# Rotary attention, residual layer norm, gated squared-ReLU feed-forward, layer norm

A Trainium2 kernel in raw Bass, and a series of changes to it. Each change is traced through the code, then its result is given.

The kernel projects q, k and v per 512-token block, rotates q and k, splits them into three bf16 parts and stores the parts in DRAM. For each of 32 heads the tensor engine forms scores, ScalarE takes the exponential and a second product with `v_aug` gives the context and the denominators. Beside this, two `ring_ps` slots carry row-maximum products, maxima transposes and context transposes to the vector engine, counted by `ring_filled` and `ring_freed`. The maxima are reduced from `tile_max`, cut into three bf16 parts by GpSimd and loaded into `q_stack`, so the score product already subtracts them. After the heads the engines run layer norm, the token-shifted feed-forward and a final norm over eight blocks, ordered by per-stage semaphores.

## The inputs

The reference program's inputs, by name, type and shape:

~~~text
L0_attn_hidden_states: float32 [2, 2048, 256]
L0_attn_Wq: float32 [256, 256]
L0_attn_bq: float32 [256]
L0_attn_Wk: float32 [256, 256]
L0_attn_bk: float32 [256]
L0_attn_Wv: float32 [256, 256]
L0_attn_bv: float32 [256]
L0_ffn_W_r: float32 [256, 256]
L0_ffn_W_k: float32 [256, 256]
L0_ffn_W_v: float32 [256, 256]
L0_ffn_mu_r: float32 [256]
L0_ffn_mu_k: float32 [256]
~~~

## The kernel

This version passes the check below.

~~~python
from contextlib import ExitStack
import numpy as np
import concourse.bass as bass
from concourse import mybir
F32 = mybir.dt.float32
BF16 = mybir.dt.bfloat16
ALU = mybir.AluOpType
ACT = mybir.ActivationFunctionType
AX = mybir.AxisListType
BATCH, SEQ, DIM = 2, 2048, 256
HEADS, HEAD_DIM = 16, 16
PAIRS = HEAD_DIM // 2
P = 128
CHUNKS = DIM // P
TOK = 512
BLOCKS = SEQ // TOK
TILES = SEQ // P
TPB = TOK // P
ALL_HEADS = BATCH * HEADS
PARTS = 3
Q_BANDS = [(0, 3), (1, 2), (2, 1)]
K_BANDS = [(0, 3), (0, 2), (0, 1)]
BANDS = sum(n for _, n in Q_BANDS)
ROWS = BANDS * HEAD_DIM
ROWS_M = ROWS + PARTS
VCOLS = 32
SCALE = float(HEAD_DIM) ** -0.5
EPS = 1e-5
DMA = 16
STACKS = 4
UNITS = TILES * BLOCKS
LOADS = len(Q_BANDS) + len(K_BANDS)
SCORE_CREDIT = 3
PV_CREDIT = 2
RING_CREDIT = 2
MAX_UNITS = 2 * TILES
RING_PER_HEAD = MAX_UNITS + 2
LEAD = 3
EARLY = 2 * LEAD
NEG_CYCLE = TILES - LEAD
CTX_CYCLE = 2
LOOPS = ALL_HEADS // STACKS - 1
EARLY_OUT = 6
REGION = 23 * 1024
def score_bank(n):
    if n == UNITS - 1:
        return 1, 2
    return n % 3, 2 if n == 1 else 3
def build(nc, x_tok, x_ch, w_qk, b_qk, w_v, b_v, w_rkv, mu, cos_t, sin_t, ident, ident_h, out):
    parts_d = nc.dram_tensor("qk_parts", (BATCH * P, 2, PARTS, 2, SEQ), BF16, kind="Internal").ap()
    with ExitStack() as ctx:
        def sb(name, shape, dt=F32):
            return ctx.enter_context(nc.sbuf_tensor(name, shape, dt))
        def pb(name, shape):
            return ctx.enter_context(nc.psum_tensor(name, shape, F32))
        def sem(name):
            return ctx.enter_context(nc.semaphore(name))
        v_all = sb("v_all", [P, ALL_HEADS, TILES, HEAD_DIM])
        ctx_all = sb("ctx_all", [P, ALL_HEADS, TILES, HEAD_DIM])
        id32 = sb("id32", [P, P])
        id16 = sb("id16", [P, P], BF16)
        q_stack = sb("q_stack", [P, STACKS, SEQ], BF16)
        k_stack = sb("k_stack", [P, STACKS, SEQ], BF16)
        v_aug = sb("v_aug", [P, 2, TILES, VCOLS])
        tile_max = sb("tile_max", [P, 2, TILES, 2])
        neg_max = sb("neg_max", [P, TILES])
        neg_rest = sb("neg_rest", [P, TILES])
        neg_cuts = sb("neg_cuts", [P, PARTS, TILES], BF16)
        zeros = sb("zeros", [P, TILES])
        neg_rows = sb("neg_rows", [P, P], BF16)
        recip = sb("recip", [P, TPB, BLOCKS])
        region = sb("region", [P, REGION])
        taken = [0]
        def cut(words, dt=F32):
            a = region[:, taken[0]:taken[0] + words]
            taken[0] += words
            return a if dt == F32 else a.bitcast(dt)
        w_qk_s = cut(CHUNKS * 4 * P).rearrange("p (c m) -> p c m", c=CHUNKS)
        w_v_s = cut(CHUNKS * DIM).rearrange("p (c n) -> p c n", c=CHUNKS)
        b_qk_s = cut(4)
        b_v_s = cut(DIM)
        cos_s = cut(SEQ)
        sin_s = cut(SEQ)
        x_blk = cut(2 * CHUNKS * TOK).rearrange("p (b c t) -> p b c t", b=2, c=CHUNKS)
        raw = cut(2 * 4 * TOK).rearrange("p (b i t) -> p b i t", b=2, i=4)
        e_cos, o_sin, o_cos, e_sin = (cut(2 * TOK).rearrange("p (s t) -> p s t", s=2) for _ in range(4))
        free = ctx_all[:, :, :, :].rearrange("p h t d -> p (h t d)").rearrange("p (w b e s t) -> p w b e s t", w=2, b=2, e=2, s=2)
        rot, rest = free[:, 0], free[:, 1]
        cuts = cut(2 * PARTS * 2 * TOK, BF16).rearrange("p (b e a s t) -> p b e a s t", b=2, e=2, a=PARTS, s=2)
        taken[0] = 0
        probs = cut(2 * BLOCKS * TOK).rearrange("p (g j t) -> p g j t", g=2, j=BLOCKS)
        ctx_turn = cut(TOK)
        w_rkv_s = cut(3 * CHUNKS * DIM).rearrange("p (w c n) -> p w c n", w=3, c=CHUNKS)
        mu_s = cut(2 * CHUNKS).rearrange("p (w c) -> p w c", w=2)
        mu_c = cut(2 * CHUNKS).rearrange("p (w c) -> p w c", w=2)
        stats = cut(BATCH * TILES * 6).rearrange("p (t s) -> p t s", s=6)
        moments = cut(BATCH * TILES * 2).rearrange("p (t s) -> p t s", s=2)
        std = cut(BATCH * TILES)
        rstd = cut(BATCH * TILES)
        eps_s = cut(1)
        taken[0] += 3
        early_end, taken[0] = taken[0], 0
        mixed = cut(2 * 2 * CHUNKS * TOK).rearrange("p (b w c t) -> p b w c t", b=2, w=2, c=CHUNKS)
        taken[0] = early_end
        y_ch = cut(2 * CHUNKS * (TOK + 4)).rearrange("p (b c t) -> p b c t", b=2, c=CHUNKS)
        prev_part = cut(2 * CHUNKS * TOK).rearrange("p (w c t) -> p w c t", w=2, c=CHUNKS)
        gated = cut(TPB * DIM).rearrange("p (t d) -> p t d", t=TPB)
        key_act = cut(2 * CHUNKS * TOK).rearrange("p (b c t) -> p b c t", b=2, c=CHUNKS)
        assert taken[0] <= REGION - BATCH * TILES * DIM
        taken[0] = REGION - BATCH * TILES * DIM
        z_all = cut(BATCH * TILES * DIM).rearrange("p (t b d) -> p t b d", b=BATCH, d=DIM)
        free = v_all[:, :, :, :].rearrange("p h t d -> p (h t d)")
        y_blk = free[:, 0:4 * TPB * DIM].rearrange("p (b t d) -> p b t d", b=4, t=TPB)
        gate = free[:, 4 * TPB * DIM:6 * TPB * DIM].rearrange("p (b t d) -> p b t d", b=2, t=TPB)
        relu = free[:, 6 * TPB * DIM:7 * TPB * DIM].rearrange("p (c t) -> p c t", c=CHUNKS)
        score_ps = [pb(f"score_ps{i}", [P, TOK]) for i in range(3)]
        ring_ps = [pb(f"ring_ps{i}", [P, 2 * TOK]) for i in range(2)]
        pv_ps = pb("pv_ps", [P, TOK])
        weights_in = sem("weights_in")
        x_in = [sem(f"x_in{i}") for i in range(2)]
        qk_ready = sem("qk_ready")
        v_ready = sem("v_ready")
        raw_ready = sem("raw_ready")
        v_stored = sem("v_stored")
        products = sem("products")
        pool_product = sem("pool_product")
        rot_ready = sem("rot_ready")
        high_ready = sem("high_ready")
        rest_ready = sem("rest_ready")
        mid_ready = sem("mid_ready")
        low_ready = sem("low_ready")
        parts_out = [sem(f"parts_out{i}") for i in range(2)]
        stack_in = [sem(f"stack_in{i}") for i in range(STACKS)]
        ones_set = sem("ones_set")
        neg_in = [sem(f"neg_in{i}") for i in range(STACKS)]
        scores_ready = sem("scores_ready")
        exps_done = sem("exps_done")
        pv_done = sem("pv_done")
        pv_copied = sem("pv_copied")
        v_aug_ready = sem("v_aug_ready")
        ring_filled = sem("ring_filled")
        ring_freed = sem("ring_freed")
        neg_ready = sem("neg_ready")
        neg_step = sem("neg_step")
        neg_cut = sem("neg_cut")
        recip_ready = sem("recip_ready")
        x_tok_in = sem("x_tok_in")
        z_ready = sem("z_ready")
        c_in = sem("c_in")
        c_small = sem("c_small")
        stat_step = sem("stat_step")
        moments_ready = sem("moments_ready")
        std_ready = sem("std_ready")
        rstd_ready = sem("rstd_ready")
        y_ready = sem("y_ready")
        y_turned = sem("y_turned")
        y_ch_ready = sem("y_ch_ready")
        edge_ready = sem("edge_ready")
        prev_ready = sem("prev_ready")
        mixed_ready = sem("mixed_ready")
        r_ready = sem("r_ready")
        k_ready = sem("k_ready")
        gate_ready = sem("gate_ready")
        relu_ready = sem("relu_ready")
        key_ready = sem("key_ready")
        kv_ready = sem("kv_ready")
        gated_ready = sem("gated_ready")
        z2_ready = sem("z2_ready")
        out_ready = sem("out_ready")
        out_done = sem("out_done")
        block = ctx.enter_context(nc.Block())
        A_GROUPS = BATCH * BLOCKS
        def after(eng, signal, count):
            if count > 0:
                eng.wait_ge(signal, count)
        def z_tile(tile):
            return z_all[:, tile % TILES, tile // TILES, :]
        def z_block(n):
            t = n % BLOCKS * TPB
            return z_all[:, t:t + TPB, n // BLOCKS, :]
        def period_ops(first=False, heads_after=2):
            for kt in range(TILES):
                ops = []
                if kt == CTX_CYCLE and not first:
                    ops.append(("ctx", -1, 0))
                for u in (2 * kt, 2 * kt + 1):
                    if u + EARLY < MAX_UNITS:
                        if heads_after >= 1:
                            ops.append(("max", 1, u + EARLY))
                            if u + EARLY == MAX_UNITS - 1:
                                ops.append(("cut", 1, 0))
                    elif heads_after >= 2:
                        ops.append(("max", 2, u + EARLY - MAX_UNITS))
                if kt == NEG_CYCLE and heads_after >= 1:
                    ops.append(("neg", 1, 0))
                yield ops
        OPENING = [("max", 0, u) for u in range(MAX_UNITS)] + [("cut", 0, 0)]
        OPENING += [("max", 1, 0), ("max", 1, 1), ("neg", 0, 0)] + [("max", 1, u) for u in range(2, EARLY)]
        def ring_len(ops):
            return sum(kind != "cut" for kind, _, _ in ops)
        def ring_base(h):
            if isinstance(h, int) and h == 0:
                return ring_len(OPENING)
            if isinstance(h, int) and h == ALL_HEADS - 1:
                return ring_base(h - 1) + RING_PER_HEAD - EARLY
            return ring_len(OPENING) + h * RING_PER_HEAD - 1
        def ctx_read(h):
            if isinstance(h, int) and h >= ALL_HEADS - 2:
                return RING_TOTAL - (ALL_HEADS - 1 - h)
            return ring_base(h + 1) + 2 * CTX_CYCLE + 1
        def neg_read(h):
            known = isinstance(h, int)
            at = [op for ops in period_ops(known and h == 0, min(2, ALL_HEADS - 1 - h) if known else 2)
                  for op in ops]
            return ring_base(h) + ring_len(at[:at.index(("neg", 1, 0)) + 1])
        RING_TOTAL = ring_base(ALL_HEADS - 1) + 2
        def head(i, l):
            return i * STACKS + 1 + l, (1 + l) % STACKS
        def use(i, l, ahead=0):
            return i + (1 + l + ahead) // STACKS + 1
        @block.sync
        def _(sp):
            def load_x(n):
                after(sp, v_ready, 2 * (n - 1))
                sp.dma_start(x_blk[:, n % 2], x_ch[:, :, n * TOK:(n + 1) * TOK].rearrange("c p t -> p c t"))\
                    .then_inc(x_in[n % 2], DMA)
            def store_parts(n):
                b, t = n // BLOCKS, n % BLOCKS
                sp.wait_ge(low_ready, n + 1)
                sp.dma_start(parts_d[b * P:(b + 1) * P, :, :, :, t * TOK:(t + 1) * TOK].rearrange(
                    "r e a s t -> r (e a s) t"), cuts[:, n % 2].rearrange("p e a s t -> p (e a s) t"))\
                    .then_inc(parts_out[n % 2], DMA)
            def load_stacks(h, buf):
                band = 0
                for a, reps in Q_BANDS:
                    src = parts_d[bass.ds(h * PAIRS, PAIRS), :, a, 0, :].rearrange("i e t -> (i e) t")
                    sp.dma_start(q_stack[band * HEAD_DIM:(band + reps) * HEAD_DIM, buf, :],
                                 src.unsqueeze(0).broadcast_to([reps, HEAD_DIM, SEQ])).then_inc(stack_in[buf], DMA)
                    band += reps
                band = 0
                for a, reps in K_BANDS:
                    src = parts_d[bass.ds(h * PAIRS, PAIRS), :, a:a + reps, 1, :]
                    sp.dma_start(k_stack[band * HEAD_DIM:(band + reps) * HEAD_DIM, buf, :],
                                 src.rearrange("i e a t -> a (i e) t")).then_inc(stack_in[buf], DMA)
                    band += reps
            def load_neg(reads, buf):
                sp.wait_ge(ring_freed, RING_CREDIT + reads)
                for a in range(PARTS):
                    sp.dma_start(q_stack[ROWS + a:ROWS + a + 1, buf, :],
                                 neg_rows[a * TILES:(a + 1) * TILES, :]).then_inc(neg_in[buf], DMA)
            load_x(0)
            load_x(1)
            load_x(2)
            for n in range(A_GROUPS):
                if n + 3 < A_GROUPS:
                    load_x(n + 3)
                store_parts(n)
                if n == BLOCKS + 1:
                    for i in range(2):
                        sp.wait_ge(parts_out[i], DMA * BLOCKS // 2)
                    for h in range(STACKS):
                        load_stacks(h, h)
            sp.wait_ge(v_stored, 2 * A_GROUPS)
            for i in range(2):
                sp.wait_ge(parts_out[i], DMA * A_GROUPS // 2)
            for b in range(BATCH):
                sp.dma_start(z_all[:, :, b, :], x_tok[b * SEQ:(b + 1) * SEQ, :].rearrange("(t p) d -> p t d", p=P))\
                    .then_inc(x_tok_in, DMA)
            sp.dma_start(w_rkv_s, w_rkv.rearrange("w (c p) n -> p w c n", p=P)).then_inc(c_in, DMA)
            sp.dma_start(mu_s, mu).then_inc(c_in, DMA)
            load_neg(ring_len(OPENING[:OPENING.index(("neg", 0, 0)) + 1]), 0)
            def period(i, l, refill=True, last=False):
                h, buf = head(i, l)
                if not last:
                    load_neg(neg_read(h), (buf + 1) % STACKS)
                if refill:
                    sp.wait_ge(scores_ready, (h + 1) * UNITS)
                    load_stacks(h + STACKS, buf)
            period(-1, STACKS - 1)
            with sp.Fori(0, LOOPS - 1) as i:
                for l in range(STACKS):
                    period(i, l)
            for n in range((LOOPS - 1) * STACKS, ALL_HEADS - 1):
                period(n // STACKS, n % STACKS, n + 1 + STACKS < ALL_HEADS, n + 1 == ALL_HEADS - 1)
            out_t = out.rearrange("(t p) d -> p t d", p=P)
            for g in range(A_GROUPS):
                sp.wait_ge(out_ready, (g + 1) * TPB)
                sp.dma_start(out_t[:, g * TPB:(g + 1) * TPB, :], z_block(g))\
                    .then_inc(out_done, DMA)
            sp.wait_ge(out_done, DMA * A_GROUPS)
        @block.tensor
        def _(pe):
            pe.sem_inc(pv_done, PV_CREDIT)
            pe.wait_ge(weights_in, 8 * DMA)
            for n in range(A_GROUPS):
                par = n % 2
                pe.wait_ge(x_in[par], (n // 2 + 1) * DMA)
                for i in range(4):
                    after(pe, raw_ready, 4 * (n - 1) + i + 1)
                    o = ring_ps[i // 2][:, (i % 2) * TOK:(i % 2 + 1) * TOK]
                    for c in range(CHUNKS):
                        mm = pe.matmul(o, w_qk_s[:, c, i * P:(i + 1) * P], x_blk[:, par, c, :],
                                       start=c == 0, stop=c == CHUNKS - 1)
                    mm.then_inc(qk_ready, 1)
                for half in range(2):
                    after(pe, v_stored, 2 * (n - 1) + half + 1)
                    for k in range(2):
                        lo = (2 * half + k) * P
                        for c in range(CHUNKS):
                            mm = pe.matmul(score_ps[half][:, k * DIM:(k + 1) * DIM],
                                           x_blk[:, par, c, lo:lo + P], w_v_s[:, c, :],
                                           start=c == 0, stop=c == CHUNKS - 1, skip_group_check=True)
                    mm.then_inc(v_ready, 1)
            def ring_op(kind, unit, k, buf):
                slot = ring_ps[slot_of[0]]
                slot_of[0] ^= 1
                pe.wait_ge(ring_freed, k + 1)
                if kind == "max":
                    qt, half = unit // 2, unit % 2
                    for c in range(2):
                        lo = (2 * half + c) * TOK
                        yield pe.matmul(slot[:, c * TOK:(c + 1) * TOK], q_stack[0:ROWS, buf, qt * P:(qt + 1) * P],
                                        k_stack[0:ROWS, buf, lo:lo + TOK], start=True, stop=True)
                elif kind == "neg":
                    yield neg_product(slot)
                else:
                    for c in range(TPB):
                        mm = pe.transpose(slot[:, c * P:(c + 1) * P], ctx_turn[:, c * P:(c + 1) * P], id32[:, :])
                    yield mm
            slot_of = [0]
            def neg_product(slot):
                return pe.matmul(slot[0:PARTS * TILES, 0:P], neg_cuts[:, :, :].rearrange("p a t -> p (a t)"), id16[:, :],
                                 start=True, stop=True)
            def pv(h, kt, buf2):
                for j in range(BLOCKS):
                    pe.wait_ge(exps_done, SCORE_CREDIT + h * UNITS + kt * BLOCKS + j + 1)
                    mm = pe.matmul(pv_ps[j * VCOLS:(j + 1) * VCOLS, :], v_aug[:, buf2, kt, :],
                                   probs[:, kt % 2, j, :], start=kt == 0, stop=kt == TILES - 1,
                                   skip_group_check=True)
                mm.then_inc(pv_done, 1)
            def ring_ops(ops, k, i, l):
                h, buf = head(i, l)
                for kind, ahead, unit in ops:
                    parity = (buf + ahead) % 2
                    if kind == "cut":
                        continue
                    if kind == "max" and unit == 0:
                        pe.wait_ge(stack_in[(buf + ahead) % STACKS], use(i, l, ahead) * LOADS * DMA)
                    if kind == "neg":
                        pe.wait_ge(neg_cut, h + ahead + 1)
                    if kind == "ctx":
                        pe.wait_ge(pv_copied, h + ahead + 1)
                    work = list_products(kind, unit, k, (buf + ahead) % STACKS)
                    for mm in work:
                        yield
                    k = k + 1
            def list_products(kind, unit, k, buf):
                left = {"max": 2, "neg": 1, "ctx": 1}[kind]
                for mm in ring_op(kind, unit, k, buf):
                    left -= 1
                    if not left:
                        mm.then_inc(ring_filled, 1)
                    yield mm
            def period(i, l, first=False, heads_after=2):
                h, buf = head(i, l)
                k = ring_base(h)
                pe.wait_ge(neg_in[buf], use(i, l) * PARTS * DMA)
                for kt, ops in enumerate(period_ops(first, heads_after)):
                    work = ring_ops(ops, k, i, l)
                    k = k + ring_len(ops)
                    for j in range(BLOCKS):
                        n = kt * BLOCKS + j
                        bank, back = score_bank(n)
                        pe.wait_ge(exps_done, SCORE_CREDIT + h * UNITS + n - back + 1)
                        pe.matmul(score_ps[bank][:, :], k_stack[0:ROWS_M, buf, kt * P:(kt + 1) * P],
                                  q_stack[0:ROWS_M, buf, j * TOK:(j + 1) * TOK],
                                  start=True, stop=True).then_inc(scores_ready, 1)
                        next(work, None)
                    for _ in work:
                        pass
                    if kt == 0:
                        if not first:
                            pv(h - 1, TILES - 1, (buf + 1) % 2)
                    else:
                        if kt == 1:
                            pe.wait_ge(v_aug_ready, h + 1)
                            if not first:
                                pe.wait_ge(pv_copied, h)
                        pv(h, kt - 1, buf % 2)
            pe.wait_ge(ones_set, 2)
            pe.wait_ge(raw_ready, 4 * A_GROUPS)
            pe.wait_ge(v_stored, 2 * A_GROUPS)
            for _ in ring_ops(OPENING, 0, -1, STACKS - 1):
                pass
            period(-1, STACKS - 1, first=True)
            with pe.Fori(0, LOOPS) as i:
                for l in range(STACKS):
                    period(i, l)
            for l in range(STACKS - 1):
                period(LOOPS, l, heads_after=STACKS - 2 - l)
            pv(ALL_HEADS - 1, TILES - 1, (ALL_HEADS - 1) % 2)
            for _ in ring_ops([("ctx", 0, 0)], RING_TOTAL - 1, LOOPS, STACKS - 2):
                pass
            def turn(n):
                pe.wait_ge(y_ready, n + 1)
                after(pe, y_ch_ready, n)
                for c in range(CHUNKS):
                    for q in range(TPB):
                        mm = pe.transpose(score_ps[c][:, q * P:(q + 1) * P],
                                          y_blk[:, n % 4, q, c * P:(c + 1) * P], id32[:, :])
                mm.then_inc(y_turned, 1)
            def value(n):
                pe.wait_ge(key_ready, n + 1)
                after(pe, gated_ready, n)
                for q in range(TPB):
                    for c in range(CHUNKS):
                        mm = pe.matmul(ring_ps[1][:, q * DIM:(q + 1) * DIM],
                                       key_act[:, n % 2, c, q * P:(q + 1) * P], w_rkv_s[:, 2, c, :],
                                       start=c == 0, stop=c == CHUNKS - 1, skip_group_check=True)
                mm.then_inc(kv_ready, 1)
            pe.wait_ge(c_in, 2 * DMA)
            pe.wait_ge(ring_freed, RING_CREDIT + RING_TOTAL)
            turn(0)
            for n in range(A_GROUPS):
                if n + 1 < A_GROUPS:
                    turn(n + 1)
                pe.wait_ge(mixed_ready, n + 1)
                after(pe, gate_ready, n)
                for q in range(TPB):
                    for c in range(CHUNKS):
                        mm = pe.matmul(ring_ps[0][:, q * DIM:(q + 1) * DIM], mixed[:, n % 2, 0, c, q * P:(q + 1) * P],
                                       w_rkv_s[:, 0, c, :], start=c == 0, stop=c == CHUNKS - 1,
                                       skip_group_check=True)
                mm.then_inc(r_ready, 1)
                if n:
                    value(n - 1)
                after(pe, relu_ready, n)
                for m, o in enumerate((score_ps[2], pv_ps)):
                    for c in range(CHUNKS):
                        mm = pe.matmul(o[:, :], w_rkv_s[:, 1, c, m * P:(m + 1) * P], mixed[:, n % 2, 1, c, :],
                                       start=c == 0, stop=c == CHUNKS - 1)
                mm.then_inc(k_ready, 1)
            value(A_GROUPS - 1)
        @block.scalar
        def _(act):
            n_in = 0
            for dst, src in ((w_qk_s, w_qk.rearrange("(c p) m -> p c m", p=P)),
                             (w_v_s, w_v.rearrange("(c p) n -> p c n", p=P)),
                             (b_qk_s, b_qk), (b_v_s, b_v.partition_broadcast(P)),
                             (cos_s, cos_t), (sin_s, sin_t), (id32[:, :], ident), (id16[:, :], ident_h)):
                act.dma_start(dst, src).then_inc(weights_in, DMA)
                n_in += 1
            assert n_in == 8
            act.wait_ge(weights_in, 8 * DMA)
            def take(n, i):
                act.wait_ge(qk_ready, 4 * n + i + 1)
                if i == 0:
                    after(act, rot_ready, n - 1)
                act.activation(raw[:, n % 2, i, :], ring_ps[i // 2][:, (i % 2) * TOK:(i % 2 + 1) * TOK],
                               ACT.Identity, bias=b_qk_s[:, i:i + 1]).then_inc(raw_ready, 1)
            def cut_high(n):
                act.wait_ge(rot_ready, n + 1)
                after(act, parts_out[n % 2], n // 2 * DMA)
                act.activation(cuts[:, n % 2, :, 0], rot[:, n % 2], ACT.Copy).then_inc(high_ready, 1)
            def cut_mid(n):
                act.wait_ge(rest_ready, n + 1)
                act.activation(cuts[:, n % 2, :, 1], rest[:, n % 2], ACT.Copy).then_inc(mid_ready, 1)
            for n in range(A_GROUPS + 2):
                for i in range(4):
                    if i == 2 and 1 <= n <= A_GROUPS:
                        cut_high(n - 1)
                    if i == 3 and n >= 2:
                        cut_mid(n - 2)
                    if n < A_GROUPS:
                        take(n, i)
            act.sem_inc(exps_done, SCORE_CREDIT)
            def period(i, l, first=False):
                h, _ = head(i, l)
                for kt in range(TILES):
                    if kt == 1 and not first:
                        copy_pv(h)
                    act.wait_ge(pv_done, h * TILES + kt + 1)
                    for j in range(BLOCKS):
                        n = kt * BLOCKS + j
                        act.wait_ge(scores_ready, h * UNITS + n + 1)
                        act.activation(probs[:, kt % 2, j, :], score_ps[score_bank(n)[0]][:, :], ACT.Exp,
                                       scale=SCALE).then_inc(exps_done, 1)
            def copy_pv(h):
                act.wait_ge(pv_done, PV_CREDIT + h * TILES)
                if not isinstance(h, int) or h > 1:
                    act.wait_ge(recip_ready, h)
                act.copy(ctx_turn, pv_ps[:, :]).then_inc(pv_copied, 1)
            period(-1, STACKS - 1, first=True)
            with act.Fori(0, LOOPS) as i:
                for l in range(STACKS):
                    period(i, l)
            for l in range(STACKS - 1):
                period(LOOPS, l)
            copy_pv(ALL_HEADS)
            def std_of(lo, hi, signal):
                act.wait_ge(moments_ready, signal)
                act.activation(std[:, lo:hi], moments[:, lo:hi, 1], ACT.Sqrt, bias=eps_s).then_inc(std_ready, 1)
            def take_turned(n):
                act.wait_ge(y_turned, n + 1)
                after(act, mixed_ready, n)
                for c in range(CHUNKS):
                    ins = act.copy(y_ch[:, n % 2, c, 1:TOK + 1], score_ps[c][:, :])
                ins.then_inc(y_ch_ready, 1)
                act.wait_ge(edge_ready, n + 1)
                act.wait_ge(y_ch_ready, n + 1)
                for w in range(2):
                    for c in range(CHUNKS):
                        ins = act.mul(prev_part[:, w, c, :], y_ch[:, n % 2, c, 0:TOK], mu_c[:, w, c:c + 1])
                ins.then_inc(prev_ready, 1)
            act.wait_ge(c_small, 1)
            std_of(0, TILES, TILES)
            take_turned(0)
            std_of(TILES, BATCH * TILES, BATCH * TILES)
            for n in range(A_GROUPS):
                if n + 1 < A_GROUPS:
                    take_turned(n + 1)
                act.wait_ge(r_ready, n + 1)
                after(act, gated_ready, n - 1)
                act.activation(gate[:, n % 2].rearrange("p t d -> p (t d)"), ring_ps[0][:, :], ACT.Sigmoid)\
                    .then_inc(gate_ready, 1)
                act.wait_ge(k_ready, n + 1)
                after(act, key_ready, n)
                for c, o in enumerate((score_ps[2], pv_ps)):
                    ins = act.activation(relu[:, c, :], o[:, :], ACT.Relu)
                ins.then_inc(relu_ready, 1)
                if n == EARLY_OUT:
                    std_of(0, EARLY_OUT * TPB, (BATCH * BLOCKS + EARLY_OUT) * TPB)
            std_of(EARLY_OUT * TPB, BATCH * TILES, 2 * BATCH * TILES)
        @block.gpsimd
        def _(pool):
            pool.memset(k_stack[ROWS:ROWS_M, :, :], 1.0).then_inc(ones_set, 1)
            pool.wait_ge(ones_set, 1)
            pool.memset(zeros[:, :], 0.0)
            pool.memset(v_aug[:, :, :, HEAD_DIM + 1:VCOLS], 0.0)
            pool.memset(v_aug[:, :, :, HEAD_DIM:HEAD_DIM + 1], 1.0).then_inc(ones_set, 1)
            pool.wait_ge(ones_set, 2)
            pool.wait_ge(weights_in, 8 * DMA)
            for n in range(A_GROUPS + 1):
                if n < A_GROUPS:
                    t = n % BLOCKS
                    sin_b = sin_s[:, t * TOK:(t + 1) * TOK].unsqueeze(1).broadcast_to([P, 2, TOK])
                    pool.wait_ge(raw_ready, 4 * n + 4)
                    after(pool, rot_ready, n)
                    pool.tensor_tensor(o_sin, raw[:, n % 2, 2:4, :], sin_b, ALU.mult).then_inc(pool_product, 1)
                if n:
                    pool.wait_ge(high_ready, n)
                    after(pool, low_ready, n - 2)
                    pool.tensor_tensor(rest[:, (n - 1) % 2], rot[:, (n - 1) % 2], cuts[:, (n - 1) % 2, :, 0],
                                       ALU.subtract).then_inc(rest_ready, 1)
            def lay_v(h, buf2, waits):
                if waits:
                    pool.wait_ge(pv_done, PV_CREDIT + (h - 1) * TILES)
                pool.tensor_tensor(v_aug[:, buf2, :, 0:HEAD_DIM], v_all[:, h],
                                   zeros[:, :].unsqueeze(2).broadcast_to([P, TILES, HEAD_DIM]), ALU.add).then_inc(v_aug_ready, 1)
            def cut_maxima(h):
                pool.wait_ge(neg_ready, h + 1)
                pool.tensor_tensor(neg_cuts[:, 0, :], neg_max[:, :], zeros[:, :], ALU.add).then_inc(neg_step, 1)
                pool.wait_ge(neg_step, h * 3 + 1)
                pool.tensor_tensor(neg_rest[:, :], neg_max[:, :], neg_cuts[:, 0, :], ALU.subtract).then_inc(neg_step, 1)
                pool.wait_ge(neg_step, h * 3 + 2)
                pool.tensor_tensor(neg_cuts[:, 1, :], neg_rest[:, :], zeros[:, :], ALU.add).then_inc(neg_step, 1)
                pool.wait_ge(neg_step, h * 3 + 3)
                pool.tensor_tensor(neg_cuts[:, 2, :], neg_rest[:, :], neg_cuts[:, 1, :], ALU.subtract)\
                    .then_inc(neg_cut, 1)
            def add_context(h):
                pool.wait_ge(ring_freed, RING_CREDIT + ctx_read(h))
                z = z_heads[:, :, h, :]
                pool.tensor_tensor(z, z, ctx_all[:, h], ALU.add).then_inc(z_ready, 1)
            pool.wait_ge(v_stored, 2 * A_GROUPS)
            lay_v(0, 0, False)
            lay_v(1, 1, False)
            cut_maxima(0)
            pool.wait_ge(x_tok_in, BATCH * DMA)
            z_heads = z_all.rearrange("p t b (h d) -> p t (b h) d", d=HEAD_DIM)
            cut_maxima(1)
            with pool.Fori(0, ALL_HEADS // 2 - 1) as i:
                for l in range(2):
                    lay_v(2 * i + l + 2, l, True)
                    add_context(2 * i + l)
                    cut_maxima(2 * i + l + 2)
            for h in (ALL_HEADS - 2, ALL_HEADS - 1):
                add_context(h)
        @block.vector
        def _(dve):
            def rotate(n):
                t = n % BLOCKS
                cos_b, sin_b = (a[:, t * TOK:(t + 1) * TOK].unsqueeze(1).broadcast_to([P, 2, TOK])
                                for a in (cos_s, sin_s))
                even, odd = raw[:, n % 2, 0:2, :], raw[:, n % 2, 2:4, :]
                dve.wait_ge(raw_ready, 4 * n + 4)
                dve.tensor_tensor(e_cos, even, cos_b, ALU.mult)
                dve.tensor_tensor(o_cos, odd, cos_b, ALU.mult)
                dve.tensor_tensor(e_sin, even, sin_b, ALU.mult).then_inc(products, 1)
                dve.wait_ge(products, n + 1)
                dve.wait_ge(pool_product, n + 1)
                after(dve, rest_ready, n - 1)
                after(dve, high_ready, n - 1)
                dve.tensor_tensor(rot[:, n % 2, 0], e_cos, o_sin, ALU.subtract)
                dve.tensor_tensor(rot[:, n % 2, 1], o_cos, e_sin, ALU.add).then_inc(rot_ready, 1)
            def take_v(n):
                for half in range(2):
                    dve.wait_ge(v_ready, 2 * n + half + 1)
                    for k in range(2):
                        tile = TPB * (n % BLOCKS) + 2 * half + k
                        heads = slice(n // BLOCKS * HEADS, (n // BLOCKS + 1) * HEADS)
                        ins = dve.tensor_tensor(
                            v_all[:, heads, tile, :],
                            score_ps[half][:, k * DIM:(k + 1) * DIM].rearrange("p (h d) -> p h d", d=HEAD_DIM),
                            b_v_s.rearrange("p (h d) -> p h d", d=HEAD_DIM), ALU.add)
                    ins.then_inc(v_stored, 1)
            def cut_low(n):
                dve.wait_ge(mid_ready, n + 1)
                dve.tensor_tensor(cuts[:, n % 2, :, 2], rest[:, n % 2], cuts[:, n % 2, :, 1], ALU.subtract)\
                    .then_inc(low_ready, 1)
            dve.wait_ge(weights_in, 8 * DMA)
            for n in range(A_GROUPS):
                if n:
                    take_v(n - 1)
                rotate(n)
                if n >= 2:
                    cut_low(n - 2)
            take_v(A_GROUPS - 1)
            dve.sem_inc(recip_ready, 1)
            dve.sem_inc(ring_freed, RING_CREDIT)
            slot_of = [0]
            def ring_reads(ops, k, i, l):
                h, buf = head(i, l)
                for kind, ahead, unit in ops:
                    parity = (buf + ahead) % 2
                    if kind == "cut":
                        dve.wait_ge(ring_freed, RING_CREDIT + k)
                        dve.tensor_reduce(neg_max[:, :], tile_max[:, parity], AX.X, ALU.max, negate=True)\
                            .then_inc(neg_ready, 1)
                        continue
                    slot = ring_ps[slot_of[0]]
                    slot_of[0] ^= 1
                    dve.wait_ge(ring_filled, k + 1)
                    if kind == "max":
                        if unit == 0 and ahead == 2:
                            dve.wait_ge(neg_ready, h + 1)
                        dve.reduce_max(tile_max[:, parity, unit // 2, unit % 2:unit % 2 + 1], slot[:, :], AX.X)\
                            .then_inc(ring_freed, 1)
                    elif kind == "neg":
                        if ahead:
                            dve.wait_ge(neg_in[buf], use(i, l) * PARTS * DMA)
                        dve.tensor_copy(neg_rows[0:PARTS * TILES, :], slot[0:PARTS * TILES, 0:P])\
                            .then_inc(ring_freed, 1)
                    else:
                        dve.wait_ge(ring_freed, RING_CREDIT + k)
                        turned = slot[:, 0:TOK].rearrange("p (c j v) -> p c j v", c=TPB, j=BLOCKS)
                        dve.reciprocal(recip[:, :, :], turned[:, :, :, HEAD_DIM]).then_inc(recip_ready, 1)
                        dve.wait_ge(recip_ready, h + ahead + 2)
                        o = ctx_all[:, h + ahead].rearrange("p (j c) d -> p c j d", c=TPB)
                        dve.tensor_tensor(o, turned[:, :, :, 0:HEAD_DIM],
                                          recip[:, :, :].unsqueeze(3).broadcast_to([P, TPB, BLOCKS, HEAD_DIM]), ALU.mult)\
                            .then_inc(ring_freed, 1)
                    k = k + 1
            stat_count = [0]
            def tile_stats(tiles):
                base = stat_count[0]
                stat_count[0] += len(tiles)
                for n, tile in enumerate([*tiles, None]):
                    if tile is not None:
                        dve.bn_stats(stats[:, tile, :], z_tile(tile)).then_inc(stat_step, 1)
                    if n:
                        dve.wait_ge(stat_step, base + n)
                        dve.bn_aggr(moments[:, tiles[n - 1], :], stats[:, tiles[n - 1], :]).then_inc(moments_ready, 1)
            def invert(lo, hi, signal):
                dve.wait_ge(std_ready, signal)
                dve.reciprocal(rstd[:, lo:hi], std[:, lo:hi]).then_inc(rstd_ready, 1)
                dve.wait_ge(rstd_ready, signal)
            def normalise(n):
                after(dve, y_turned, n - 1)
                for q in range(TPB):
                    tile = n * TPB + q
                    ins = dve.tensor_scalar(y_blk[:, n % 4, q, :], z_tile(tile), moments[:, tile, 0:1],
                                            rstd[:, tile:tile + 1], ALU.subtract, ALU.mult)
                ins.then_inc(y_ready, 1)
            def mix(n):
                if n % BLOCKS == 0:
                    after(dve, prev_ready, n - 1)
                    dve.memset(y_ch[:, n % 2, :, 0:1], 0.0).then_inc(edge_ready, 1)
                else:
                    dve.wait_ge(y_ch_ready, n)
                    dve.tensor_copy(y_ch[:, n % 2, :, 0:1], y_ch[:, (n + 1) % 2, :, TOK:TOK + 1])\
                        .then_inc(edge_ready, 1)
                dve.wait_ge(prev_ready, n + 1)
                after(dve, k_ready, n - 1)
                for w in range(2):
                    for c in range(CHUNKS):
                        ins = dve.scalar_tensor_tensor(mixed[:, n % 2, w, c, :], y_ch[:, n % 2, c, 1:TOK + 1],
                                                       mu_s[:, w, c:c + 1], prev_part[:, w, c, :],
                                                       ALU.mult, ALU.add)
                ins.then_inc(mixed_ready, 1)
            def square(n):
                dve.wait_ge(relu_ready, n + 1)
                after(dve, kv_ready, n - 1)
                dve.tensor_tensor(key_act[:, n % 2], relu, relu, ALU.mult).then_inc(key_ready, 1)
            def finish(n):
                dve.wait_ge(kv_ready, n + 1)
                dve.wait_ge(gate_ready, n + 1)
                dve.tensor_tensor(gated.rearrange("p t d -> p (t d)"), ring_ps[1][:, :],
                                  gate[:, n % 2].rearrange("p t d -> p (t d)"), ALU.mult).then_inc(gated_ready, 1)
                dve.wait_ge(gated_ready, n + 1)
                dve.tensor_tensor(z_block(n), gated, y_blk[:, n % 4], ALU.add)\
                    .then_inc(z2_ready, 1)
                dve.wait_ge(z2_ready, n + 1)
                tile_stats(range(n * TPB, (n + 1) * TPB))
            def give(lo, hi):
                for tile in range(lo, hi):
                    dve.tensor_scalar(z_tile(tile), z_tile(tile), moments[:, tile, 0:1],
                                      rstd[:, tile:tile + 1], ALU.subtract, ALU.mult).then_inc(out_ready, 1)
            def period(i, l, first=False, heads_after=2):
                h, _ = head(i, l)
                k = ring_base(h)
                for ops in period_ops(first, heads_after):
                    ring_reads(ops, k, i, l)
                    k = k + ring_len(ops)
            first, second = 4, 12
            ring_reads(OPENING[:first], 0, -1, STACKS - 1)
            cut_low(A_GROUPS - 2)
            ring_reads(OPENING[first:second], first, -1, STACKS - 1)
            cut_low(A_GROUPS - 1)
            ring_reads(OPENING[second:], second, -1, STACKS - 1)
            period(-1, STACKS - 1, first=True)
            with dve.Fori(0, LOOPS) as i:
                for l in range(STACKS):
                    period(i, l)
            for l in range(STACKS - 1):
                period(LOOPS, l, heads_after=STACKS - 2 - l)
            dve.wait_ge(c_in, 2 * DMA)
            dve.memset(eps_s, EPS)
            dve.tensor_scalar(mu_c, mu_s, -1.0, 1.0, ALU.mult, ALU.add).then_inc(c_small, 1)
            dve.wait_ge(z_ready, HEADS)
            tile_stats(range(TILES))
            ring_reads([("ctx", 0, 0)], RING_TOTAL - 1, LOOPS, STACKS - 2)
            dve.wait_ge(ring_freed, RING_CREDIT + RING_TOTAL)
            invert(0, TILES, 1)
            normalise(0)
            normalise(1)
            dve.wait_ge(z_ready, ALL_HEADS)
            tile_stats(range(TILES, TILES + TILES // 2))
            mix(0)
            tile_stats(range(TILES + TILES // 2, BATCH * TILES))
            invert(TILES, BATCH * TILES, 2)
            for n in range(A_GROUPS):
                if n:
                    square(n - 1)
                if n + 2 < A_GROUPS:
                    normalise(n + 2)
                if n + 1 < A_GROUPS:
                    mix(n + 1)
                if n:
                    finish(n - 1)
                if n == EARLY_OUT + 1:
                    invert(0, EARLY_OUT * TPB, 3)
                    give(0, EARLY_OUT * TPB)
            square(A_GROUPS - 1)
            finish(A_GROUPS - 1)
            invert(EARLY_OUT * TPB, BATCH * TILES, 4)
            give(EARLY_OUT * TPB, BATCH * TILES)
def rotary_tables():
    inv = np.power(np.float32(10000.0), np.float32(-2.0) * np.arange(PAIRS, dtype=np.float32) / np.float32(HEAD_DIM))
    ang = np.arange(SEQ, dtype=np.float32)[None, :] * inv.astype(np.float32)[:, None]
    return (np.tile(np.cos(ang).astype(np.float32), (HEADS, 1)), np.tile(np.sin(ang).astype(np.float32), (HEADS, 1)))
def kernel(**inputs):
    import concourse.bacc as bacc
    from concourse.bass_utils import run_bass_kernel_spmd
    import ml_dtypes
    x = np.asarray(inputs["L0_attn_hidden_states"]).reshape(BATCH * SEQ, DIM)
    wq, wk, wv = (np.asarray(inputs[f"L0_attn_W{n}"]) for n in "qkv")
    bq, bk, bv = (np.asarray(inputs[f"L0_attn_b{n}"]) for n in "qkv")
    even, odd = np.arange(0, DIM, 2), np.arange(1, DIM, 2)
    cos_t, sin_t = rotary_tables()
    arrays = {
        "x_tok": x,
        "x_ch": np.ascontiguousarray(x.T).reshape(CHUNKS, P, BATCH * SEQ),
        "w_qk": np.concatenate([wq[:, even], wk[:, even], wq[:, odd], wk[:, odd]], axis=1),
        "b_qk": np.stack([bq[even], bk[even], bq[odd], bk[odd]], axis=1),
        "w_v": wv,
        "b_v": bv,
        "w_rkv": np.stack([np.asarray(inputs[f"L0_ffn_W_{n}"]).T for n in "rkv"]),
        "mu": np.stack([np.asarray(inputs[f"L0_ffn_mu_{n}"]).reshape(CHUNKS, P) for n in "rk"]).transpose(2, 0, 1),
        "cos_t": cos_t,
        "sin_t": sin_t,
        "ident": np.eye(P, dtype=np.float32),
        "ident_h": np.eye(P, dtype=ml_dtypes.bfloat16),
    }
    arrays = {n: np.ascontiguousarray(a) for n, a in arrays.items()}
    nc = bacc.Bacc("TRN2", target_bir_lowering=False, num_devices=1)
    args = [nc.dram_tensor(n, a.shape, mybir.dt.from_np(a.dtype), kind="ExternalInput").ap()
            for n, a in arrays.items()]
    out = nc.dram_tensor("out", (BATCH * SEQ, DIM), F32, kind="ExternalOutput").ap()
    build(nc, *args, out)
    r = run_bass_kernel_spmd(nc, [arrays], core_ids=[0])
    return r.results[0]["out"].reshape(BATCH, SEQ, DIM)
~~~

## The check

Each version is built for the chip and then run in the instruction-level simulator with its race detector on. The run must end, and the outputs must be finite and agree with the reference within bounds. A version can fail by a data race (a PSUM bank conflict among them), a semaphore race, a deadlock, NaN or inf, wrong values, a read of memory that it has not written, or a refusal by the build. The simulator fills memory that was never written with NaN and refuses most reads of bytes that still belong to an earlier tile.

## Change 1, to the kernel above

~~~diff
--- before.py
+++ after.py
@@ -62,11 +62,10 @@
         q_stack = sb("q_stack", [P, STACKS, SEQ], BF16)
         k_stack = sb("k_stack", [P, STACKS, SEQ], BF16)
         v_aug = sb("v_aug", [P, 2, TILES, VCOLS])
-        tile_max = sb("tile_max", [P, 2, TILES, 2])
+        tile_max = sb("tile_max", [P, TILES, 2])
         neg_max = sb("neg_max", [P, TILES])
         neg_rest = sb("neg_rest", [P, TILES])
         neg_cuts = sb("neg_cuts", [P, PARTS, TILES], BF16)
-        zeros = sb("zeros", [P, TILES])
         neg_rows = sb("neg_rows", [P, P], BF16)
         recip = sb("recip", [P, TPB, BLOCKS])
         region = sb("region", [P, REGION])
@@ -341,7 +340,6 @@
             def ring_ops(ops, k, i, l):
                 h, buf = head(i, l)
                 for kind, ahead, unit in ops:
-                    parity = (buf + ahead) % 2
                     if kind == "cut":
                         continue
                     if kind == "max" and unit == 0:
@@ -535,10 +533,8 @@
         def _(pool):
             pool.memset(k_stack[ROWS:ROWS_M, :, :], 1.0).then_inc(ones_set, 1)
             pool.wait_ge(ones_set, 1)
-            pool.memset(zeros[:, :], 0.0)
             pool.memset(v_aug[:, :, :, HEAD_DIM + 1:VCOLS], 0.0)
             pool.memset(v_aug[:, :, :, HEAD_DIM:HEAD_DIM + 1], 1.0).then_inc(ones_set, 1)
-            pool.wait_ge(ones_set, 2)
             pool.wait_ge(weights_in, 8 * DMA)
             for n in range(A_GROUPS + 1):
                 if n < A_GROUPS:
@@ -555,15 +551,14 @@
             def lay_v(h, buf2, waits):
                 if waits:
                     pool.wait_ge(pv_done, PV_CREDIT + (h - 1) * TILES)
-                pool.tensor_tensor(v_aug[:, buf2, :, 0:HEAD_DIM], v_all[:, h],
-                                   zeros[:, :].unsqueeze(2).broadcast_to([P, TILES, HEAD_DIM]), ALU.add).then_inc(v_aug_ready, 1)
+                pool.tensor_copy(v_aug[:, buf2, :, 0:HEAD_DIM], v_all[:, h]).then_inc(v_aug_ready, 1)
             def cut_maxima(h):
                 pool.wait_ge(neg_ready, h + 1)
-                pool.tensor_tensor(neg_cuts[:, 0, :], neg_max[:, :], zeros[:, :], ALU.add).then_inc(neg_step, 1)
+                pool.tensor_copy(neg_cuts[:, 0, :], neg_max[:, :]).then_inc(neg_step, 1)
                 pool.wait_ge(neg_step, h * 3 + 1)
                 pool.tensor_tensor(neg_rest[:, :], neg_max[:, :], neg_cuts[:, 0, :], ALU.subtract).then_inc(neg_step, 1)
                 pool.wait_ge(neg_step, h * 3 + 2)
-                pool.tensor_tensor(neg_cuts[:, 1, :], neg_rest[:, :], zeros[:, :], ALU.add).then_inc(neg_step, 1)
+                pool.tensor_copy(neg_cuts[:, 1, :], neg_rest[:, :]).then_inc(neg_step, 1)
                 pool.wait_ge(neg_step, h * 3 + 3)
                 pool.tensor_tensor(neg_cuts[:, 2, :], neg_rest[:, :], neg_cuts[:, 1, :], ALU.subtract)\
                     .then_inc(neg_cut, 1)
@@ -631,19 +626,16 @@
             def ring_reads(ops, k, i, l):
                 h, buf = head(i, l)
                 for kind, ahead, unit in ops:
-                    parity = (buf + ahead) % 2
                     if kind == "cut":
                         dve.wait_ge(ring_freed, RING_CREDIT + k)
-                        dve.tensor_reduce(neg_max[:, :], tile_max[:, parity], AX.X, ALU.max, negate=True)\
+                        dve.tensor_reduce(neg_max[:, :], tile_max[:, :, :], AX.X, ALU.max, negate=True)\
                             .then_inc(neg_ready, 1)
                         continue
                     slot = ring_ps[slot_of[0]]
                     slot_of[0] ^= 1
                     dve.wait_ge(ring_filled, k + 1)
                     if kind == "max":
-                        if unit == 0 and ahead == 2:
-                            dve.wait_ge(neg_ready, h + 1)
-                        dve.reduce_max(tile_max[:, parity, unit // 2, unit % 2:unit % 2 + 1], slot[:, :], AX.X)\
+                        dve.reduce_max(tile_max[:, unit // 2, unit % 2:unit % 2 + 1], slot[:, :], AX.X)\
                             .then_inc(ring_freed, 1)
                     elif kind == "neg":
                         if ahead:
~~~

The change drops `tile_max` to one buffer, removes the `neg_ready` wait in `ring_reads`, deletes `zeros`, and uses `tensor_copy` in `lay_v` and `cut_maxima`. Two things are to be checked: whether each `tensor_reduce` of `tile_max` is ordered before the next head's `reduce_max` overwrites it, and whether the `v_aug` memsets are ordered before every reader without GpSimd's wait for `ones_set` to reach 2.

In `OPENING` the vector engine does 32 `max` reads for head 0, then the `cut`, then `("max", 1, 0)`. The `cut` waits for `ring_freed` at `RING_CREDIT + k` = 34, reads all of `tile_max` and adds 1 to `neg_ready`. The following `reduce_max` writes unit 0's column of the same buffer and waits only for `ring_filled` at `k + 1` = 33. The tensor engine sends that increment after `ring_freed` at 33, the credit of 2 plus 31 reads, and after `stack_in`; neither covers the reduction.

The Trainium skill ("VectorE: DVE Perf Modes") calls the drain between two Vector ops a start-to-start gap, not a data-visibility fence. With no wait on `neg_ready` left on this engine, head 1's write is unordered against head 0's read.

The `v_aug` memsets write columns 16 to 31 and `lay_v` writes 0 to 15. The tensor engine reads all 32 behind its own `pe.wait_ge(ones_set, 2)`, so that place holds. The single `tile_max` is a data race.

Verdict: it fails with a data race.

Result: the version failed with a data race.

~~~text
RaceCondition: Single-core race (core 0)
WRITE(tile_max) without proper synchronization with prior op READ(tile_max) which is DVE instruction #113, but this WRITE is only synchronized with DVE instructions through #112.
Prior Instruction I-7107 : DVE TensorReduce wait:S[ring_freed]>=34 out=[dt.float32@neg_max_set:[[16, 128], [1, 16]]] in=[dt.float32@tile_max_set:[[32, 128], [2, 16], [1, 2]]] op=AluOpType.max axis=AxisListType.X negate=True  update:S[neg_ready]++1
Current Instruction I-7109 : DVE TensorReduce wait:S[ring_filled]>=33 out=[dt.float32@tile_max_set:[[32, 128], [1, 1]]] in=[dt.float32@ring_ps0_set:[[1024, 128], [1, 1024]]] op=AluOpType.max axis=AxisListType.X  update:S[ring_freed]++1
~~~

## Change 2, to the kernel above

~~~diff
--- before.py
+++ after.py
@@ -282,6 +282,9 @@
                     period(i, l)
             for n in range((LOOPS - 1) * STACKS, ALL_HEADS - 1):
                 period(n // STACKS, n % STACKS, n + 1 + STACKS < ALL_HEADS, n + 1 == ALL_HEADS - 1)
+            sp.wait_ge(ring_freed, RING_CREDIT + RING_TOTAL)
+            sp.dma_start(w_rkv_s, w_rkv.rearrange("w (c p) n -> p w c n", p=P)).then_inc(c_in, DMA)
+            sp.dma_start(mu_s, mu).then_inc(c_in, DMA)
             out_t = out.rearrange("(t p) d -> p t d", p=P)
             for g in range(A_GROUPS):
                 sp.wait_ge(out_ready, (g + 1) * TPB)
@@ -329,7 +332,7 @@
                     yield mm
             slot_of = [0]
             def neg_product(slot):
-                return pe.matmul(slot[0:PARTS * TILES, 0:P], neg_cuts[:, :, :].rearrange("p a t -> p (a t)"), id16[:, :],
+                return pe.matmul(slot[0:PARTS * TILES, 0:P], neg_cuts.rearrange("p a t -> p (a t)"), id16[:, :],
                                  start=True, stop=True)
             def pv(h, kt, buf2):
                 for j in range(BLOCKS):
@@ -341,7 +344,6 @@
             def ring_ops(ops, k, i, l):
                 h, buf = head(i, l)
                 for kind, ahead, unit in ops:
-                    parity = (buf + ahead) % 2
                     if kind == "cut":
                         continue
                     if kind == "max" and unit == 0:
@@ -407,7 +409,7 @@
                 for c in range(CHUNKS):
                     for q in range(TPB):
                         mm = pe.transpose(score_ps[c][:, q * P:(q + 1) * P],
-                                          y_blk[:, n % 4, q, c * P:(c + 1) * P], id32[:, :])
+                                          y_blk[:, n % 3, q, c * P:(c + 1) * P], id32[:, :])
                 mm.then_inc(y_turned, 1)
             def value(n):
                 pe.wait_ge(key_ready, n + 1)
@@ -631,7 +633,7 @@
             def ring_reads(ops, k, i, l):
                 h, buf = head(i, l)
                 for kind, ahead, unit in ops:
-                    parity = (buf + ahead) % 2
+                    parity = (l + ahead) % 2
                     if kind == "cut":
                         dve.wait_ge(ring_freed, RING_CREDIT + k)
                         dve.tensor_reduce(neg_max[:, :], tile_max[:, parity], AX.X, ALU.max, negate=True)\
~~~

The change adds a second load of `w_rkv_s` and `mu_s` after the attention loop, indexes `y_blk` by `n % 3` in `turn`, and derives the `tile_max` parity from `l`. Two things are to be checked: whether the second load is ordered against every reader of `w_rkv_s` and `mu_s`, and whether `turn` reads the `y_blk` slot that `normalise` wrote for the same block.

The first load of `w_rkv_s` and `mu_s` brings `c_in` to 32. The second, worth another 32, is issued when `ring_freed` reaches `RING_CREDIT + RING_TOTAL` = 2 + 1088. The tensor and vector engines each wait on `c_in` once, for `2 * DMA` = 32, which the first load alone satisfies. The vector engine's last `ctx` read supplies the final `ring_freed` increment, and that engine then goes on to `mix(0)`, whose `scalar_tensor_tensor` reads `mu_s[:, w, c:c + 1]` behind `prev_ready` at 1. No line holds it until `c_in` is 64, so the read is unordered against the second DMA's write. Both loads copy the same input, so the bytes do not change; the ordering rule is what breaks.

`normalise` writes `y_blk[:, n % 4, q, :]` and `turn` reads slot `n % 3`. Blocks 0 to 2 agree, but `turn(3)` reads slot 0 while block 3 lies in slot 3: a second fault. `turn(3)` needs `y_ready` at 4, which `normalise(3)` gives after `mix(0)`, so the race on `mu_s` is met first.

Verdict: it fails with a data race.

Result: the version failed with a data race.

~~~text
RaceCondition: Single-core race (core 0)
READ(region) without proper synchronization with prior op WRITE(region) that updates c_in to 64, but this READ only waited on c_in >= 32. The prior op is SDMA packets on HWDGE queue of SP (qSPDynamicHW) engines 0,1,2,3,4,5,6,7,8,9,10,11,12,13,14,15 (#309 on engine 0).
Prior Instruction I-342 :  SP DMACopy out=[dt.float32@region_set+6144:[[23552, 128], [1, 4]]] in=[dt.float32@mu_set:[[4, 128], [1, 4]]] queue=qSPDynamicHW mode=Copy oob_is_err=True cce_op=AluOpType.bypass single_packet=False ant_dge_precooked=True  update:S[c_in]+=16
[cut]
~~~

## Change 3, to the kernel above

~~~diff
--- before.py
+++ after.py
@@ -341,7 +341,7 @@
             def ring_ops(ops, k, i, l):
                 h, buf = head(i, l)
                 for kind, ahead, unit in ops:
-                    parity = (buf + ahead) % 2
+                    parity = (l + ahead) % 2
                     if kind == "cut":
                         continue
                     if kind == "max" and unit == 0:
@@ -563,7 +563,7 @@
                 pool.wait_ge(neg_step, h * 3 + 1)
                 pool.tensor_tensor(neg_rest[:, :], neg_max[:, :], neg_cuts[:, 0, :], ALU.subtract).then_inc(neg_step, 1)
                 pool.wait_ge(neg_step, h * 3 + 2)
-                pool.tensor_tensor(neg_cuts[:, 1, :], neg_rest[:, :], zeros[:, :], ALU.add).then_inc(neg_step, 1)
+                pool.tensor_copy(neg_cuts[:, 1, :], neg_rest[:, :]).then_inc(neg_step, 1)
                 pool.wait_ge(neg_step, h * 3 + 3)
                 pool.tensor_tensor(neg_cuts[:, 2, :], neg_rest[:, :], neg_cuts[:, 1, :], ALU.subtract)\
                     .then_inc(neg_cut, 1)
@@ -631,7 +631,7 @@
             def ring_reads(ops, k, i, l):
                 h, buf = head(i, l)
                 for kind, ahead, unit in ops:
-                    parity = (buf + ahead) % 2
+                    parity = (l + ahead) % 2
                     if kind == "cut":
                         dve.wait_ge(ring_freed, RING_CREDIT + k)
                         dve.tensor_reduce(neg_max[:, :], tile_max[:, parity], AX.X, ALU.max, negate=True)\
~~~

The change computes the parity in both ring functions from `l` rather than `buf`, and writes the second cut in `cut_maxima` with `tensor_copy`. Two things are to be checked: whether `tensor_copy` rounds `neg_rest` into `neg_cuts[:, 1, :]` as the addition of `zeros` did, and whether every head's maxima are written to and reduced from the same half of `tile_max`.

`neg_rest` is fp32 and `neg_cuts` is `BF16`. The removed form added `zeros`, which the memset fills with 0.0, so its fp32 sum was `neg_rest` itself, up to the sign of a zero, converted to bf16 on the store. `tensor_copy` converts the same value on the same store. It runs behind `neg_step` at `h * 3 + 2`, after the subtraction that wrote `neg_rest`, and still adds the third `neg_step` of the head. The last subtraction waits for `h * 3 + 3` and uses the stored second cut, so the third cut takes what the second left over.

In `ring_reads` the old parity was (1 + l + `ahead`) % 2, because `buf` is `(1 + l) % STACKS` and `STACKS` is even. The new one is its complement in every call, so both halves simply swap. For head g it is (g + 1) % 2: head 2 is half 1 at l = 3, `ahead` 2, and again at l = 0, `ahead` 1, where its `cut` reduces it. Reuse by head h + 2 still waits for `neg_ready` at `h + 1`. Writes and reductions agree.

Verdict: it passes the check.

Result: the version passed the check.
